# A change to a kernel

A Trainium2 kernel in Tile for eight cores. Each change is traced through the code before it is run; then its result is given, and at the end why.

## The inputs

From the reference program:

~~~python
kernel_name = 'mk_sandwich_d1_jaxref_r4_2e5e98'
~~~

The reference program's inputs, by name, type and shape, before any split over the cores:

~~~text
L0_attn_hidden: bfloat16 [8, 512, 256]
L0_attn_norm1_w: bfloat16 [256]
L0_attn_norm2_w: bfloat16 [256]
L0_attn_g_wq: bfloat16 [256, 256]
L0_attn_g_kv_down: bfloat16 [256, 64]
L0_attn_g_k_up: bfloat16 [64, 64]
L0_attn_g_v_up: bfloat16 [64, 64]
L0_attn_g_wo: bfloat16 [256, 256]
L0_attn_l_wq: bfloat16 [256, 256]
L0_attn_l_wk: bfloat16 [256, 64]
L0_attn_l_wv: bfloat16 [256, 64]
L0_attn_l_wo: bfloat16 [256, 256]
L0_ffn_gate_w: bfloat16 [256, 8]
L0_ffn_w1: bfloat16 [8, 256, 1024]
L0_ffn_w2: bfloat16 [8, 1024, 256]
L0_ffn_w3: bfloat16 [8, 256, 1024]
~~~

## The kernel

This version passes the check below. Parts that the changes do not touch are left out, as marked.

~~~python
from contextlib import ExitStack
import numpy as np
import ml_dtypes
from concourse import mybir
import concourse.bass as bass
from concourse.replica_groups import (
    PhysicalAddress,
    get_dma_mask_from_physical,
    logical_to_physical_core_id,
)
F = mybir.dt.float32
R = mybir.dt.float32r
B = mybir.dt.bfloat16
ALU = mybir.AluOpType
ACT = mybir.ActivationFunctionType
AX = mybir.AxisListType
CORES = ("core_a", "core_b", "hbm")
def input_shard_spec():
    return {"L0_attn_hidden": (CORES, None, None)}
def _consts():
    r = np.arange(128)
    f = np.zeros((128, 512), np.float32)
# ... lines 23 to 30 left out
    for li, base in enumerate((1e6, 1e4)):
# ... lines 32 to 35 left out
        for d in range(16):
            tab[d] = c[d // 2]
            tab[16 + d] = -s[d // 2] if d % 2 == 0 else s[d // 2]
        tabs[:, 512 * li : 512 * li + 512] = np.tile(tab, (4, 1))
    k = np.arange(128)[:, None]
    q = np.arange(192)[None, :]
    m = np.zeros((128, 1002), np.float32)
    m[:, 1000] = np.arange(128) + 1
# ... lines 44 to 46 left out
    m[:, 704:832] = np.eye(128)
    m[:, 832:992] = np.arange(1, 161)[None]
    m[:, 992:1000] = np.arange(8)[None]
    m[:, 320:448] = ((q >= k) & (q - k < 64))[:, :128]
    m[:, 0:128] = (q[:, :128] >= k)
    m[:, 128:320] = (q >= k) & (q - k < 64)
    return f, sel, tabs, m.astype(ml_dtypes.bfloat16)
def kernel(tc, ins, outs):
# ... lines 55 to 60 left out
    I = {k[3:]: v for k, v in ins.items()}
    G, V, S, T = nc.gpsimd, nc.vector, nc.scalar, nc.tensor
    with ExitStack() as es:
        P = es.enter_context(tc.sbuf_pool(name="sb", bufs=1))
        pid = nc.sync.partition_id()
        D = es.enter_context(tc.tile_pool(name="dr", bufs=1, space=bass.MemoryType.DRAM))
        NCH = 2
        CW = 4 // NCH
        every = D.tile([NCH, 8, 128 * CW, 256], B, name="every", addr_space="Local")
        cc = es.enter_context(tc.collective(replica_groups=[list(range(8))], shared_outs=[every[:]], sems=NCH))
        x = P.tile([128, 4, 256], B, name="x")
        mk = P.tile([128, 1002], B, name="mk")
        w1 = P.tile([128, 8, 2, 1024], B, name="w1")
        w3 = P.tile([128, 8, 2, 1024], B, name="w3")
        w2 = P.tile([128, 8, 8, 256], B, name="w2")
        gw_b = P.tile([128, 2, 8], B, name="gw_b")
        bias = P.tile([128, 4], F, name="bias")
        tmp4 = P.tile([128, 4], F, name="tmp4")
        tmp4b = P.tile([128, 4], F, name="tmp4b")
        h = P.tile([128, 4, 256], F, name="h")
        xn = P.tile([128, 4, 256], F, name="xn")
        xsb = P.tile([128, 4, 256], B, name="xsb")
        posm = P.tile([128, 4, 8], F, name="posm")
        pg = P.tile([128, 2, 4, 8], B, name="pg")
        iop = P.tile([128, 2], F, name="iop")
        scr = D.tile([8, 2, 512], B, name="scr", addr_space="Local")
        yo = P.tile([128, 4, 256], B, name="yo")
        fl = P.tile([128, 8], F, name="fl")
        good = P.tile([128, 8], F, name="good")
        flag = P.tile([1, 1], mybir.dt.int32, name="flag")
        V.memset(bias[:, 0:1], 1e-5)
        V.memset(bias[:, 1:2], 1e-6)
        V.memset(bias[:, 2:3], -4.0)
        V.memset(bias[:, 3:4], 1e-11)
        V.memset(fl[:], 0.0)
        def attention(safe):
            with ExitStack() as ph:
                attention_body(safe, ph)
        def attention_body(safe, ph):
            sfx = "r" if safe else ""
            Q = ph.enter_context(tc.sbuf_pool(name="at" + sfx, bufs=1))
            Q2 = ph.enter_context(tc.sbuf_pool(name="at2" + sfx, bufs=2))
            PS = ph.enter_context(tc.psum_pool(name="ps" + sfx, bufs=1))
            big = lambda: PS.tile([128, 2, 512], F, name="big", tag="big", bufs=2)
            side = {}
            def side_pool(name):
                if side:
                    side["cm"].__exit__(None, None, None)
                side["cm"] = tc.psum_pool(name=name + sfx, bufs=1, reuse_waits="tile")
                side["pool"] = side["cm"].__enter__()
            side_pool("ac0")
            ph.callback(lambda: side["cm"].__exit__(None, None, None))
            acc = lambda: side["pool"].tile([128, 512], F, name="acc", tag="acc", bufs=2)
            third = lambda: side["pool"].tile([128, 2, 512], F, name="third", tag="third", bufs=1)
            ndt = lambda: PS.tile([128, 512], F, name="nd", tag="nd", bufs=2)
            wm = Q.tile([128, 128], B, name="wm")
            V.memset(wm[:], 0.5)
            identF = Q.tile([128, 128], F, name="identF")
            ib0 = Q.tile([128, 128], B, name="ib0")
# ... lines 120 to 123 left out
            xv = I["attn_hidden"][0].rearrange("(t p) d -> p t d", p=128)
            if not safe:
                nc.sync.dma_start(out=x[:, 0:2], in_=xv[:, 0:2])
                S.dma_start(out=x[:, 2:4], in_=xv[:, 2:4])
            kvd_b = Q.tile([128, 2, 64], B, name="kvd_b")
            nc.sync.dma_start(out=kvd_b[:], in_=I["attn_g_kv_down"][:, :].rearrange("(k p) n -> p k n", p=128))
            wq_b = Q.tile([128, 2, 2, 256], B, name="wq_b")
            S.dma_start(out=wq_b[:, 0], in_=I["attn_g_wq"][:, :].rearrange("(k p) n -> p k n", p=128))
            nw = Q.tile([128, 2, 2], B, name="nw")
            nc.sync.dma_start(out=nw[:, 0, :], in_=I["attn_norm1_w"][:].rearrange("(k p) -> p k", p=128))
            up_b = Q.tile([64, 2, 64], B, name="up_b")
            nc.sync.dma_start(out=up_b[:, 0, :], in_=I["attn_g_k_up"][:, :])
            nc.sync.dma_start(out=up_b[:, 1, :], in_=I["attn_g_v_up"][:, :])
            cs = Q.tile([128, 384], R, name="cs")
            G.dma_start(out=cs[:], in_=cf_d[:, 128:512])
            tabs = Q.tile([128, 2, 512], F, name="tabs")
            S.dma_start(out=tabs[:, 0], in_=ctab_d[:, 0:512])
            sel = Q.tile([32, 5, 128], R, name="sel")
# ... lines 142 to 145 left out
            wo_b = Q.tile([128, 2, 2, 256], B, name="wo_b")
# ... lines 147 to 151 left out
            lkv_b = Q.tile([128, 2, 2, 64], B, name="lkv_b")
# ... lines 153 to 163 left out
            nwf = Q.tile([128, 2, 2], F, name="nwf")
            wqc = Q.tile([128, 2, 4, 2, 128], R, name="wqc")
            kupv = Q.tile([64, 256], R, name="kupv")
            kvdT = Q.tile([64, 256], R, name="kvdT")
            wkv = Q.tile([128, 2, 256], R, name="wkv")
            wkc = Q.tile([128, 2, 128], R, name="wkc")
            wv = Q.tile([128, 2, 64], R, name="wv")
            wo = Q.tile([128, 2, 2, 256], R, name="wo")
            vp = Q.tile([128, 2, 4, 4, 48], B, name="vp")
            onp = Q.tile([128, 48], B, name="onp")
# ... lines 174 to 176 left out
            G.tensor_copy(kupv[:, 192:256], vp[0:64, 0, 0, 0:2, 0:32])
            def warm(n, where=acc):
                if not safe:
                    ps = where()
                    for _ in range(n):
                        T.matmul(ps[:], wm[:], wm[:].unsqueeze(1).to_broadcast([128, 4, 128]), start=True, stop=True)
            def rotcols(dst, src):
                d = dst.rearrange("p a n (h c) -> p a n h c", h=2)
                G.tensor_copy(d[:, :, :, 0], src)
                dr = d[:, :, :, 1].rearrange("p a n (i two) -> p a n i two", two=2)
                sr = src.rearrange("p a n (i two) -> p a n i two", two=2)
                for w in range(2):
                    G.tensor_copy(dr[:, :, :, :, w], sr[:, :, :, :, 1 - w])
            def wq_build(li):
                rotcols(
                    wqc[:, li].rearrange("p t k (g c) -> p t (k g) c", g=4),
                    wq_b[:, li].rearrange("p k (g t d) -> p t (k g) d", g=4, t=4),
                )
            def v4(ap):
                return ap.rearrange("p (a g c) -> p a g c", a=1, g=4)
            epsI = Q.tile([128, 128], R, name="epsI")
# ... lines 198 to 202 left out
            mv = Q.tile([128, 4, 2], F, name="ln0_mv")
            nm = Q.tile([128, 4], F, name="nm")
            eb = Q.tile([128, 4], F, name="eb")
            ebr = Q.tile([128, 4, 128], R, name="ebr")
            rv = Q.tile([128, 4], F, name="rv")
            rstd = Q.tile([128, 4], F, name="rstd0")
            def pair_stats(out, ins):
                sts = [Q2.tile([128, V.BN_STATS_DIM], F, name="bnst%d" % i, tag="bnst%d" % i) for i in range(len(ins))]
                for st, a in zip(sts, ins):
                    V.bn_stats(out=st[:], in_=a)
                for st, o in zip(sts, out):
                    V.bn_aggr(out=o, in_=st[:])
# ... lines 215 to 224 left out
            def late_setup():
                rsq(rstd[:], mv[:, :, 1], bias[:, 0:1], tmp4[:])
                for t in range(4):
                    G.tensor_scalar(h[:, t], xn[:, t], rstd[:, t : t + 1], None, ALU.mult)
            onerow = am = None
            if safe:
                onerow = Q.tile([128, 128], R, name="onerow")
                am = Q.tile([128, 3, 128], F, name="am")
# ... lines 233 to 239 left out
            def row_maxima(li, qcr, t):
                cols = Q.tile([128, 4, 128], F, name="mxc", tag="mxc")
                V.memset(cols[:], 0.0)
                for i in range(4):
                    for g in range(4):
# ... lines 245 to 249 left out
                        sm = Q2.tile([128, 512], F, name="sm", tag="sm", bufs=1)
# ... lines 251 to 259 left out
                negmax = Q.tile([128, 512], R, name="negmax", tag="negmax")
                V.tensor_scalar(negmax[:], pt[:], -1.0, None, ALU.mult)
                return negmax
            EXP = dict(func=ACT.Exp, bias=0.0 if safe else bias[:, 2:3], scale=0.25)
            def fold_kv():
                pk = fold[:, 0]
                for kt in range(2):
                    T.matmul(pk[0:64, 128 * kt : 128 * kt + 128], kvd_b[:, kt], ib0[:], start=True, stop=True)
                S.activation(out=kvdT[:], in_=pk[0:64, 0:256], func=ACT.Copy)
            def fold_kv2():
                pw = fold[:, 1]
                for kt in range(2):
                    T.matmul(pw[:, 256 * kt : 256 * kt + 256], kvdT[:, 128 * kt : 128 * kt + 128], kupv[:], start=True, stop=True)
                S.activation(out=wkv[:].rearrange("p k c -> p (k c)"), in_=pw, func=ACT.Copy)
            def xt_half(li, xt, src, half):
                one = li == 1 and half == 0
                pa = acc() if half == 0 else ndt()
# ... lines 277 to 287 left out
            def layer(li, xt, h, tail):
                tab = tabs[:, li]
                qcr = Q.tile([128, 5, 512], R, name="qc", tag="qc")
# ... lines 291 to 296 left out
                def qproj(t):
                    for kt in range(2):
                        T.matmul(qb[t], wqc[:, li, t, kt], xt[:, kt], start=kt == 0, stop=kt == 1)
                def square(t):
                    sq = Q2.tile([128, 512], R, name="sq", tag="sq", bufs=3)
                    S.activation(out=sq[:], in_=kb[:] if t == 4 else qb[t], func=ACT.Square)
                    return sq
                def epssq(dst):
                    for u in range(4):
                        T.matmul(dst[:, 128 * u : 128 * u + 128], ebr[:, u], epsI[:], start=u == 0, stop=False, skip_group_check=True)
                def meansq(dst, t, sq, last):
                    off = 128 - 4 * t
                    T.matmul(dst, zsum[:, off : off + 128], sq[:], start=False, stop=last, skip_group_check=True)
                def rsqrt_rows(ss, nm):
                    rt = Q.tile([32, 512], F, name="rt" + nm)
                    rs = Q.tile([32, 512], R, name="rs" + nm)
                    S.activation(out=rt[:], in_=ss[0:32], func=ACT.Ln, bias=bias[0:32, 1:2])
                    S.activation(out=rs[:], in_=rt[:], func=ACT.Exp, scale=-0.5)
                    return rs
                def bcast(t, rs):
                    bc = acc()
                    T.matmul(bc[:], sel[0:20, t], rs[0:20], start=True, stop=True)
                    return bc
                def rope(t):
                    V.tensor_mul(qcr[:, t], qb[t], tab)
# ... lines 322 to 325 left out
                kc = Q2.tile([128, 512], R, name="kc", bufs=1)
# ... lines 327 to 365 left out
                at = Q.tile([128, 2, 512], R, name="at", tag="at")
                wid = (512, 384, 256, 128) if li == 0 else (192, 192, 192, 128)
                segs = ((0,), (1,), (2, 3)) if li == 0 else ((0, 1), (2, 3))
                NS = len(segs)
                nd = {}
                negmax = {}
                def score(t, si, blk, pt, buf):
                    js = segs[si]
                    if safe and si == 0 and blk == 0:
                        negmax[t] = row_maxima(li, qcr, t)
                    sc = buf()
                    o = 0
                    for j in js:
                        for b in range(2):
                            r = slice(64 * blk + 32 * b, 64 * blk + 32 * b + 32)
                            T.matmul(sc[:, b, o : o + wid[j]], qcr[r, 4, 128 * j : 128 * j + 128], qcr[r, t, 128 * j : 128 * j + wid[j]], start=True, stop=not safe)
                            if safe:
                                T.matmul(sc[:, b, o : o + wid[j]], onerow[r, :], negmax[t][r, 128 * j : 128 * j + wid[j]], start=False, stop=True)
                        o += wid[j]
                    S.activation(out=pt[:, 2 * blk : 2 * blk + 2, 0:o], in_=sc[:, :, 0:o], **EXP)
                def mask(si, pt):
                    js = segs[si]
                    if li == 0 and len(js) == 1:
                        pm, m = pt[:, :, 0:128], mk[:, 0:128].unsqueeze(1).to_broadcast([128, 4, 128])
                    elif li == 0:
                        pm = pt[:].rearrange("p g (u c) -> p g u c", u=2)[:, :, :, 0:128]
                        m = mk[:, 0:128].unsqueeze(1).unsqueeze(1).to_broadcast([128, 4, 2, 128])
                    elif si == 0:
                        pm = pt[:].rearrange("p g (u c) -> p g u c", u=2)
                        m = mk[:, 128:320].unsqueeze(1).unsqueeze(1).to_broadcast([128, 4, 2, 192])
                    else:
                        pm, m = pt[:, :, 0:320], mk[:, 128:448].unsqueeze(1).to_broadcast([128, 4, 320])
                    V.tensor_mul(pm, pm, m)
                def pv(t, si, pt, i):
                    pr, tt = t // 2, t % 2
                    if (tt, si, i) == (0, 0, 0):
                        nd[pr] = (ndt(), ndt())
                    lo = 16 if tt == 0 else 0
                    o = 0
                    for j in segs[si]:
                        q0, w = 128 * j, wid[j]
                        for g in range(4):
                            lhs = vp[:, li, j, g, lo : lo + 32] if i == 1 else onp[:, lo : lo + 32]
                            T.matmul(nd[pr][i][32 * g : 32 * g + 32, q0 : q0 + w], lhs, pt[:, g, o : o + w], start=(tt, j) == (0, 0), stop=(tt, j) == (1, 3), skip_group_check=True)
                        o += w
                lds = [Q2.tile([128, 512], F, name="ld", tag="ld", bufs=2) for _ in range(2)]
                def guard(pr):
                    if not safe:
                        V.tensor_reduce(out=fl[:, 2 * li + pr : 2 * li + pr + 1], in_=lds[pr][:], axis=AX.X, op=ALU.max, apply_absolute_value=True)
                def finish(pr, c0, c1, part=3):
                    den, num = nd[pr]
                    ld = lds[pr]
                    c = slice(c0, c1)
                    if part & 1:
                        nd["rec"] = rec = Q2.tile([128, 512], F, name="rec", bufs=1)
                        S.activation(out=ld[:, c], in_=den[:, c], func=ACT.Ln)
                        S.activation(out=rec[:, c], in_=ld[:, c], func=ACT.Exp, scale=-1.0)
                    rec = nd["rec"]
                    if part == 3:
                        V.tensor_mul(at[:, pr, c], num[:, c], rec[:, c])
                    elif part == 1:
                        V.tensor_copy(at[:, pr, c], num[:, c])
                    else:
                        V.tensor_mul(at[:, pr, c], at[:, pr, c].bitcast(F), rec[:, c])
                LAG = 0 if safe else 2
                steps = [(t, si) for t in range(4) for si in range(NS)]
                pts = {}
                bufs = [big, big, big if safe else third]
                if not safe:
                    side_pool("th%d" % li)
                def scale(t):
                    bc = third()[:, 0] if t == 1 else ndt()[:]
                    T.matmul(bc, sel[0:20, t], rsb[0:20], start=True, stop=True)
                    V.tensor_mul(qcr[:, t], qc[:, t], bc)
                for n in range(len(steps) + LAG):
                    old = steps[n - LAG] if n >= LAG else None
                    if n < len(steps):
                        t, si = steps[n]
                        pt = pts[n] = Q2.tile([128, 4, 512 if li == 0 else 384], B, name="pt", tag="pt", bufs=2 if safe else 4)
                        for blk in range(2):
                            score(t, si, blk, pt, bufs[(2 * n + blk) % 3])
                            if n + blk == 0 and not safe:
                                rsb = rsqrt_rows(ssb, "b")
                        if n == 0 and not safe:
                            scale(1)
                        mask(si, pt)
                        if n == 0 and not safe:
                            scale(2)
                            scale(3)
                    if old:
                        pv(*old, pts[n - LAG], 0)
                        pv(*old, pts[n - LAG], 1)
                        if old == (1, NS - 1):
                            finish(0, 0, 512, 1)
                        if old == steps[2 * NS]:
                            finish(0, 0, 512, 2)
                            guard(0)
                        if old == (3, NS - 2):
                            finish(1, 0, 256)
                if not safe:
                    side_pool("ac%d" % (li + 1))
                def project(half):
                    po = acc()
                    for t2 in range(2):
                        t = 2 * half + t2
                        for pr in range(2):
                            T.matmul(po[:, 256 * t2 : 256 * t2 + 256], at[:, pr, 128 * t : 128 * t + 128], wo[:, li, pr], start=pr == 0, stop=pr == 1)
                    return po
                pos = [project(0)]
                finish(1, 256, 512)
                pos.append(project(1))
                for half in range(2):
                    sl = slice(2 * half, 2 * half + 2)
                    V.tensor_add(h[:, sl], h[:, sl], pos[half][:].rearrange("p (t d) -> p t d", t=2))
                tail(0)
                if li == 0:
                    guard(1)
                tail(1)
                return guard
            ENG = {mybir.EngineType.PE, mybir.EngineType.Activation, mybir.EngineType.DVE}
            with tc.manual_schedule(engines=ENG):
                warm(8)
                xt0 = Q.tile([128, 2, 512], R, name="xt", tag="xt")
                fold = big()
                fold_kv()
                xt_half(0, xt0, xn, 0)
                fold_kv2()
                warm(2)
                xt_half(0, xt0, xn, 1)
                warm(3)
                nxt = {}
                ss1 = Q.tile([128, 4], F, name="ss1")
                sqj = Q.tile([128, 256], B, name="sqj")
                eb1 = Q.tile([128, 4], F, name="eb1")
                def to_layer1(half):
                    if half == 0:
                        nxt["xt"] = Q.tile([128, 2, 512], R, name="xt", tag="xt")
                    xt_half(1, nxt["xt"], h, half)
                    sl = slice(2 * half, 2 * half + 2)
                    for t in range(2 * half, 2 * half + 2):
                        if half == 0:
                            S.activation(out=sqj[:], in_=h[:, t], func=ACT.Square, scale=1.0 / 16.0, accum_out=ss1[:, t : t + 1])
                        else:
                            V.scalar_tensor_tensor(sqj[:], h[:, t], 1.0 / 256.0, h[:, t], ALU.mult, ALU.mult, accum_out=ss1[:, t : t + 1])
                    G.tensor_scalar(eb1[:, sl], ss1[:, sl], 1e-6, None, ALU.add)
                    G.tensor_copy(ebr[:, sl], eb1[:, sl].unsqueeze(2).to_broadcast([128, 2, 128]))
                G.tensor_copy(nwf[:, 1], nw[:, 1])
                layer(0, xt0, h, to_layer1)
                wq_build(1)
                for kt in range(2):
                    rotcols(v4(wkc[:, kt]), v4(lkv_b[:, 0, kt]))
                G.tensor_copy(wv[:], lkv_b[:, 1])
                G.tensor_copy(wo[:, 1], wo_b[:, 1])
                lnw = {k: Q.tile([128, 4, 2] if k[:2] == "mv" else [128, 4], F, name="ln" + k) for k in ("mv1", "mv2", "r1", "r2", "n1", "n2", "t1", "t2")}
                xm = Q.tile([128, 4, 256], F, name="xm", tag="qc")
                xsT = Q.tile([128, 2, 2, 256], R, name="xsT", tag="xt")
                gw = Q.tile([128, 2, 8], R, name="gw")
                G.tensor_copy(gw[:], gw_b[:])
                def stats_half(src, which, half):
                    mv, r, n, tm = (lnw[k + which] for k in ("mv", "r", "n", "t"))
                    sl = slice(2 * half, 2 * half + 2)
                    ts = (2 * half, 2 * half + 1)
                    pair_stats([mv[:, t, :] for t in ts], [src[:, t, :] for t in ts])
                    S.activation(out=tm[:, sl], in_=mv[:, sl, 1], func=ACT.Ln, bias=bias[:, 0:1])
                    S.activation(out=r[:, sl], in_=tm[:, sl], func=ACT.Exp, scale=-0.5)
                def shift_half(which, half):
                    mv, r, n, tm = (lnw[k + which] for k in ("mv", "r", "n", "t"))
                    sl = slice(2 * half, 2 * half + 2)
                    G.tensor_scalar(n[:, sl], mv[:, sl, 0], -1.0, None, ALU.mult)
                    G.tensor_mul(n[:, sl], n[:, sl], r[:, sl])
                    for t in range(2 * half, 2 * half + 2):
                        S.activation(out=xm[:, t], in_=x[:, t], func=ACT.Identity, bias=lnw["n1"][:, t : t + 1])
                def residual_half(half):
                    for t in range(2 * half, 2 * half + 2):
                        V.scalar_tensor_tensor(h[:, t], h[:, t], lnw["r1"][:, t : t + 1], xm[:, t], ALU.mult, ALU.add)
                def norm_half(half):
                    for t in range(2 * half, 2 * half + 2):
                        V.tensor_scalar(xn[:, t], h[:, t], lnw["mv2"][:, t, 0:1], lnw["r2"][:, t : t + 1], ALU.subtract, ALU.mult)
                        G.tensor_copy(xsb[:, t], xn[:, t])
                def trans_half(half):
                    ps = acc()
                    for kt in range(2):
                        for t in range(2):
                            T.transpose(ps[:, 256 * kt + 128 * t : 256 * kt + 128 * t + 128], xn[:, 2 * half + t, 128 * kt : 128 * kt + 128], ident)
                    S.activation(out=xsT[:, half], in_=ps[:].rearrange("p (k c) -> p k c", k=2), func=ACT.Copy)
                def half_done(half):
                    stats_half(h, "1", half)
                    shift_half("1", half)
                G.tensor_copy(iop[:], mk[:, 1000:1002])
                guard1 = layer(1, nxt["xt"], h, half_done)
                residual_half(0)
                stats_half(h, "2", 0)
                residual_half(1)
                stats_half(h, "2", 1)
                norm_half(0)
                trans_half(0)
                norm_half(1)
                trans_half(1)
                pl = acc()
                for t in range(4):
                    for kt in range(2):
                        T.matmul(pl[:, 8 * t : 8 * t + 8], xsT[:, t // 2, kt, 128 * (t % 2) : 128 * (t % 2) + 128], gw[:, kt], start=kt == 0, stop=kt == 1)
                mx = Q.tile([128, 4, 8], F, name="mx")
                mi = Q.tile([128, 4, 8], mybir.dt.uint32, name="mi")
                lg = Q.tile([128, 4, 8], F, name="lg")
                guard1(1)
                V.tensor_copy(lg[:], pl[:, 0:32].rearrange("p (t e) -> p t e", t=4))
                for t in range(4):
                    V.max(out=mx[:, t], in_=lg[:, t])
                for t in range(4):
                    V.max_index(out=mi[:, t], in_max=mx[:, t], in_values=lg[:, t])
                mif = Q.tile([128, 4, 2], F, name="mif")
                V.tensor_copy(mif[:], mi[:, :, 0:2])
                iota8 = mk[:, 992:1000].unsqueeze(1).to_broadcast([128, 4, 8])
                oh1 = Q.tile([128, 4, 8], F, name="oh1")
                oh2 = Q.tile([128, 4, 8], F, name="oh2")
                V.tensor_tensor(oh1[:], iota8, mif[:, :, 0:1].to_broadcast([128, 4, 8]), ALU.is_equal)
                V.tensor_tensor(oh2[:], iota8, mif[:, :, 1:2].to_broadcast([128, 4, 8]), ALU.is_equal)
                selb = Q.tile([128, 4, 8], B, name="selb")
                V.tensor_add(selb[:], oh1[:], oh2[:])
                pp = acc()
                T.matmul(pp[:, 0:32], mk[:, 448:576], selb[:].rearrange("p t e -> p (t e)"), start=True, stop=False, skip_group_check=True)
                for u in range(3):
                    T.matmul(pp[:, 8 * u + 8 : 32].rearrange("p (t e) -> p t e", e=8), mk[:, 576:704], selb[:, u : u + 1].to_broadcast([128, 3 - u, 8]), start=False, stop=u == 2, skip_group_check=True)
                dl = Q.tile([128, 4, 1], F, name="dl")
                V.tensor_sub(dl[:], mx[:, :, 1:2], mx[:, :, 0:1])
                S.activation(out=dl[:], in_=dl[:], func=ACT.Exp)
                V.scalar_tensor_tensor(posm[:], pp[:, 0:32].rearrange("p (t e) -> p t e", t=4), 1.0, selb[:], ALU.add, ALU.mult)
                g1 = Q.tile([128, 4, 1], F, name="g1")
                G.tensor_scalar(g1[:], dl[:], 1.0, None, ALU.add)
                V.reciprocal(g1[:], g1[:])
                G.tensor_mul(dl[:], dl[:], g1[:])
                G.tensor_mul(oh1[:], oh1[:], g1[:].to_broadcast([128, 4, 8]))
                G.tensor_mul(oh2[:], oh2[:], dl[:].to_broadcast([128, 4, 8]))
                G.tensor_add(pg[:, 1], oh1[:], oh2[:])
        def rsq(out, in_, beps, tmp, scale=1.0):
            S.activation(out=tmp, in_=in_, func=ACT.Ln, bias=beps, scale=scale)
            S.activation(out=out, in_=tmp, func=ACT.Exp, scale=-0.5)
        def raise_flag(W2, PA):
            V.tensor_reduce(out=fl[:, 4:5], in_=posm[:], axis=AX.XY, op=ALU.max)
            V.tensor_scalar(good[:, 0:4], fl[:, 0:4], 20.0, None, ALU.is_le)
            V.tensor_scalar(good[:, 4:5], fl[:, 4:5], 160.5, None, ALU.is_le)
            one = W2.tile([128, 1], F, name="one", bufs=1)
            V.memset(one[:], 1.0)
            ps = PA.tile([128, 257], F, name="yp", tag="m", bufs=2)
            T.matmul(ps[0:1, 0:5], one[:], good[:, 0:5], start=True, stop=True)
            fs = W2.tile([1, 1], F, name="fs", bufs=1)
            V.tensor_reduce(out=fs[:], in_=ps[0:1, 0:5], axis=AX.X, op=ALU.add)
            V.tensor_copy(flag[:], fs[:])
        def experts(safe):
            with ExitStack() as xs:
                experts_body(safe, xs)
        def experts_body(safe, xs):
            sfx = "r" if safe else ""
            W2 = xs.enter_context(tc.sbuf_pool(name="wk" + sfx, bufs=2, reuse_waits="tile"))
            PA = xs.enter_context(tc.psum_pool(name="pa" + sfx, bufs=1))
            oacc = [PA.tile([128, 2, 256], F, name="oacc%d" % i) for i in range(2)]
            CAP = 160
            ib = mk[:, 704:832]
            def combine(ct, yb, first, last):
                for t in range(4):
                    T.matmul(oacc[t // 2][:, t % 2], ct[:, 128 * t : 128 * t + 128], yb[:], start=first and t % 2 == 0, stop=last, skip_group_check=True)
            def window():
                xgs, hts, cts = {}, {}, {}
                rows = W2.tile([128, 8, 2, 512], B, name="rows", bufs=1)
                rowq = W2.tile([128, 2, 2, 512], B, name="rowq", bufs=1)
                def gather(e):
                    oh = W2.tile([128, 4, CAP], B, name="oh", tag="oh", bufs=3)
                    for t in range(4):
                        V.tensor_scalar(oh[:, t], mk[:, 832:992], posm[:, t, e : e + 1], None, ALU.is_equal)
                    xg = PA.tile([128, 2, CAP], F, name="xg", tag="m", bufs=2)
                    for kt in range(2):
                        for t in range(4):
                            T.matmul(xg[:, kt], xsb[:, t, 128 * kt : 128 * kt + 128], oh[:, t], start=t == 0, stop=t == 3)
                    xgs[e] = W2.tile([128, 2, CAP], B, name="xgb", tag="xgb", bufs=3)
                    S.activation(out=xgs[e][:], in_=xg[:], func=ACT.Copy)
                def spread():
                    G.tensor_copy(pg[:, 0], posm[:])
                    tp = PA.tile([64, 128], B, name="tp", tag="m", bufs=2)
                    T.transpose(tp[:], pg[:].rearrange("p w t e -> p (w t e)"), ib)
                    tps = W2.tile([64, 128], B, name="tps", bufs=1)
                    S.activation(out=tps[:], in_=tp[:], func=ACT.Copy)
                    for w in range(2):
                        nc.sync.dma_start(out=scr[:, w].rearrange("e (t c) -> t e c", t=4), in_=tps[32 * w : 32 * w + 32, :])
                    for e0, e1 in ((0, 1), (1, 4)):
                        nc.sync.dma_start(out=rows[:, e0:e1], in_=scr[e0:e1].rearrange("(a e) w c -> a e w c", a=1).to_broadcast([128, e1 - e0, 2, 512]))
                    for k in range(4):
                        nc.sync.dma_start(
                            out=rowq[32 * k : 32 * k + 32].rearrange("p q w c -> p q (w c)"),
                            in_=scr[:].rearrange("(a q k) w c -> k a q (w c)", a=1, k=4)[k].to_broadcast([32, 2, 1024]),
                        )
                    nc.sync.dma_start(out=rows[:, 4:8], in_=scr[4:8].rearrange("(a e) w c -> a e w c", a=1).to_broadcast([128, 4, 2, 512]))
                def up(e):
                    hT = hts[e] = W2.tile([128, 8, CAP], B, name="hT", tag="hT", bufs=8)
                    for f0 in (0, 3, 6):
                        nf = min(3, 8 - f0)
                        pa = PA.tile([128, 3, CAP], F, name="pa", tag="pa", bufs=2)
                        pb = PA.tile([128, 3, CAP], F, name="pb", tag="pb", bufs=2)
                        for dst, w in ((pa, w1), (pb, w3)):
                            for f in range(nf):
                                for kt in range(2):
                                    c0 = 128 * (f0 + f)
                                    T.matmul(dst[:, f], w[:, e, kt, c0 : c0 + 128], xgs[e][:, kt], start=kt == 0, stop=kt == 1)
                        sa = W2.tile([128, 3, CAP], B, name="sa")
                        S.activation(out=sa[:, 0:nf], in_=pa[:, 0:nf], func=ACT.Silu)
                        V.tensor_mul(hT[:, f0 : f0 + nf], sa[:, 0:nf], pb[:, 0:nf])
                def gated(row, col):
                    ct = W2.tile([128, 512], B, name="ct", tag="ct", bufs=3)
                    V.scalar_tensor_tensor(ct[:], row[:, 0], iop[:, col : col + 1], row[:, 1], ALU.is_equal, ALU.mult)
                    return ct
                def down(e):
                    ct = gated(rows[:, e], 0)
                    yp = PA.tile([128, 256], F, name="yp", tag="m", bufs=2)
                    for f in range(8):
                        T.matmul(yp[:], hts[e][:, f, 0:128], w2[:, e, f], start=f == 0, stop=f == 7)
                    yb = W2.tile([128, 256], B, name="yb")
                    S.activation(out=yb[:], in_=yp[:], func=ACT.Copy)
                    return ct, yb
                def down_rest(q):
                    ct = gated(rowq[:, q], 1)
                    yp = PA.tile([128, 256], F, name="yp", tag="m", bufs=2)
                    for f in range(8):
                        for k in range(4):
                            T.matmul(yp[32 * k : 32 * k + 32, :], hts[4 * q + k][:, f, 128:160], w2[:, 4 * q + k, f], start=f == 0, stop=f == 7, skip_group_check=True)
                    yb = W2.tile([128, 256], B, name="yb")
                    S.activation(out=yb[:], in_=yp[:], func=ACT.Copy)
                    return ct, yb
                gather(0)
                spread()
                gather(1)
                up(0)
                todo = []
                for e in range(8):
# ... lines 699 to 704 left out
                    if todo:
                        combine(*todo.pop(0), e == 1 and not safe, False)
                    todo.append(down(e))
                    if e == 2 and not safe:
                        raise_flag(W2, PA)
                    if e in (4, 7):
                        todo.append(down_rest(e // 5))
                while todo:
                    a = todo.pop(0)
                    combine(*a, False, not todo and not safe)
            tc.keep_in_program_order(S.preload_act_table_set("silu_and_others"))
            if not safe:
                with tc.manual_schedule(engines={mybir.EngineType.PE}):
                    window()
            else:
                zt = W2.tile([128, 512], B, name="zt", bufs=1)
                V.memset(zt[:], 0.0)
                for i in range(2):
                    T.matmul(oacc[i][:].rearrange("p t d -> p (t d)"), zt[:, 0:128], zt[:], start=True, stop=False, skip_group_check=True)
                with tc.For_i(0, 4):
                    window()
                    V.tensor_scalar(posm[:], posm[:], -float(CAP), None, ALU.add)
            mv3 = W2.tile([128, 4, 2], F, name="mv3")
            rs3 = W2.tile([128, 4], F, name="rs3")
            nm3 = W2.tile([128, 4], F, name="nm3")
            for c in range(2):
                sl = slice(2 * c, 2 * c + 2)
                for t in range(2 * c, 2 * c + 2):
                    st = W2.tile([128, V.BN_STATS_DIM], F, name="bnst")
                    V.bn_stats(out=st[:], in_=oacc[t // 2][:, t % 2])
                    V.bn_aggr(out=mv3[:, t, :], in_=st[:])
                rsq(rs3[:, sl], mv3[:, sl, 1], bias[:, 0:1], tmp4[:, sl])
            tc.no_sync_barrier()
            for c in range(2):
                sl = slice(2 * c, 2 * c + 2)
                V.scalar_tensor_tensor(nm3[:, sl], mv3[:, sl, 0], -1.0, rs3[:, sl], ALU.mult, ALU.mult)
                for t in range(2 * c, 2 * c + 2):
                    S.activation(out=xn[:, t], in_=oacc[t // 2][:, t % 2], func=ACT.Identity, scale=rs3[:, t : t + 1], bias=nm3[:, t : t + 1])
                    V.tensor_add(yo[:, t], xn[:, t], h[:, t])
        attention(False)
        experts(False)
# ... lines 746 to 749 left out
        for arm in tc.SwitchCoreId([mybir.EngineType.Pool]):
# ... lines 751 to 754 left out
            if r:
                for c in range(NCH):
# ... lines 757 to 763 left out
                    )
            else:
                cc.wait_entry_barrier(synchronizes=[every[:]])
                n = sum(
# ... lines 768 to 778 left out
~~~

## The check

Each version is built for the chip and then run in the instruction-level simulator with its race detector on. The run must end, and the outputs must be finite and agree with the reference within bounds. A version can fail by a data race, a semaphore race, a deadlock, NaN or inf, wrong values, a read of memory that it has not written, or a refusal by the build. The simulator fills memory that was never written with NaN and refuses most reads of bytes that still belong to an earlier tile. Tile gives a tile its slot at its first write; tiles of one tag take their slots in the order in which the code first writes them, while other ready work may be reordered; a deadlock over slots is found when the kernel is built.

## Change 1, to the kernel above

~~~diff
--- before.py
+++ after.py
@@ -85,6 +85,10 @@
         iop = P.tile([128, 2], F, name="iop")
         scr = D.tile([8, 2, 512], B, name="scr", addr_space="Local")
         yo = P.tile([128, 4, 256], B, name="yo")
+        oh1 = P.tile([128, 4, 8], F, name="oh1")
+        oh2 = P.tile([128, 4, 8], F, name="oh2")
+        dl = P.tile([128, 4, 1], F, name="dl")
+        g1 = P.tile([128, 4, 1], F, name="g1")
         fl = P.tile([128, 8], F, name="fl")
         good = P.tile([128, 8], F, name="good")
         flag = P.tile([1, 1], mybir.dt.int32, name="flag")
@@ -417,10 +421,12 @@
                     ld = lds[pr]
                     c = slice(c0, c1)
                     if part & 1:
-                        nd["rec"] = rec = Q2.tile([128, 512], F, name="rec", bufs=1)
+                        if pr == 0 or c0 == 0:
+                            nd["rec", pr] = Q2.tile([128, 512], F, name="rec%d" % pr, tag=("rec", "kc")[pr], bufs=1)
+                        rec = nd["rec", pr]
                         S.activation(out=ld[:, c], in_=den[:, c], func=ACT.Ln)
                         S.activation(out=rec[:, c], in_=ld[:, c], func=ACT.Exp, scale=-1.0)
-                    rec = nd["rec"]
+                    rec = nd["rec", pr]
                     if part == 3:
                         V.tensor_mul(at[:, pr, c], num[:, c], rec[:, c])
                     elif part == 1:
@@ -457,11 +463,13 @@
                         pv(*old, pts[n - LAG], 1)
                         if old == (1, NS - 1):
                             finish(0, 0, 512, 1)
-                        if old == steps[2 * NS]:
+                        if li == 0 and old == steps[2 * NS]:
                             finish(0, 0, 512, 2)
                             guard(0)
                         if old == (3, NS - 2):
                             finish(1, 0, 256)
+                            if li == 1:
+                                finish(0, 0, 512, 2)
                 if not safe:
                     side_pool("ac%d" % (li + 1))
                 def project(half):
@@ -474,9 +482,17 @@
                 pos = [project(0)]
                 finish(1, 256, 512)
                 pos.append(project(1))
+                if li == 1:
+                    warm(9, ndt)
                 for half in range(2):
                     sl = slice(2 * half, 2 * half + 2)
-                    V.tensor_add(h[:, sl], h[:, sl], pos[half][:].rearrange("p (t d) -> p t d", t=2))
+                    if li == 0:
+                        V.tensor_add(h[:, sl], h[:, sl], pos[half][:].rearrange("p (t d) -> p t d", t=2))
+                    else:
+                        for t2 in range(2):
+                            t = 2 * half + t2
+                            V.scalar_tensor_tensor(h[:, t], pos[half][:, 256 * t2 : 256 * t2 + 256], 1.0, h[:, t], ALU.mult, ALU.add, accum_out=lnw["s1"][:, t : t + 1])
+                            S.activation(out=sqj[:], in_=h[:, t], func=ACT.Square, scale=1.0 / 16.0, accum_out=lnw["q1"][:, t : t + 1])
                 tail(0)
                 if li == 0:
                     guard(1)
@@ -516,31 +532,34 @@
                     rotcols(v4(wkc[:, kt]), v4(lkv_b[:, 0, kt]))
                 G.tensor_copy(wv[:], lkv_b[:, 1])
                 G.tensor_copy(wo[:, 1], wo_b[:, 1])
-                lnw = {k: Q.tile([128, 4, 2] if k[:2] == "mv" else [128, 4], F, name="ln" + k) for k in ("mv1", "mv2", "r1", "r2", "n1", "n2", "t1", "t2")}
-                xm = Q.tile([128, 4, 256], F, name="xm", tag="qc")
+                lnw = {k: Q.tile([128, 4, 2] if k[:2] == "mv" else [128, 4], F, name="ln" + k) for k in ("mv2", "s1", "q1", "r1", "r2", "n1", "n2", "t1", "t2")}
                 xsT = Q.tile([128, 2, 2, 256], R, name="xsT", tag="xt")
                 gw = Q.tile([128, 2, 8], R, name="gw")
                 G.tensor_copy(gw[:], gw_b[:])
-                def stats_half(src, which, half):
-                    mv, r, n, tm = (lnw[k + which] for k in ("mv", "r", "n", "t"))
+                def rstd_half(which, var, half):
                     sl = slice(2 * half, 2 * half + 2)
-                    ts = (2 * half, 2 * half + 1)
-                    pair_stats([mv[:, t, :] for t in ts], [src[:, t, :] for t in ts])
-                    S.activation(out=tm[:, sl], in_=mv[:, sl, 1], func=ACT.Ln, bias=bias[:, 0:1])
-                    S.activation(out=r[:, sl], in_=tm[:, sl], func=ACT.Exp, scale=-0.5)
-                def shift_half(which, half):
-                    mv, r, n, tm = (lnw[k + which] for k in ("mv", "r", "n", "t"))
+                    S.activation(out=lnw["t" + which][:, sl], in_=var, func=ACT.Ln, bias=bias[:, 0:1])
+                    S.activation(out=lnw["r" + which][:, sl], in_=lnw["t" + which][:, sl], func=ACT.Exp, scale=-0.5)
+                def var_half(half):
                     sl = slice(2 * half, 2 * half + 2)
-                    G.tensor_scalar(n[:, sl], mv[:, sl, 0], -1.0, None, ALU.mult)
-                    G.tensor_mul(n[:, sl], n[:, sl], r[:, sl])
-                    for t in range(2 * half, 2 * half + 2):
-                        S.activation(out=xm[:, t], in_=x[:, t], func=ACT.Identity, bias=lnw["n1"][:, t : t + 1])
+                    V.scalar_tensor_tensor(lnw["t1"][:, sl], lnw["s1"][:, sl], -1.0 / 65536.0, lnw["s1"][:, sl], ALU.mult, ALU.mult)
+                    V.tensor_add(lnw["t1"][:, sl], lnw["t1"][:, sl], lnw["q1"][:, sl])
+                    rstd_half("1", lnw["t1"][:, sl], half)
+                    G.tensor_scalar(lnw["n1"][:, sl], lnw["s1"][:, sl], -1.0 / 256.0, None, ALU.mult)
+                    G.tensor_mul(lnw["n1"][:, sl], lnw["n1"][:, sl], lnw["r1"][:, sl])
                 def residual_half(half):
                     for t in range(2 * half, 2 * half + 2):
-                        V.scalar_tensor_tensor(h[:, t], h[:, t], lnw["r1"][:, t : t + 1], xm[:, t], ALU.mult, ALU.add)
+                        V.scalar_tensor_tensor(h[:, t], h[:, t], lnw["r1"][:, t : t + 1], x[:, t], ALU.mult, ALU.add)
+                def stats_half(half):
+                    ts = (2 * half, 2 * half + 1)
+                    pair_stats([lnw["mv2"][:, t, :] for t in ts], [h[:, t, :] for t in ts])
+                    rstd_half("2", lnw["mv2"][:, ts[0] : ts[1] + 1, 1], half)
                 def norm_half(half):
-                    for t in range(2 * half, 2 * half + 2):
-                        V.tensor_scalar(xn[:, t], h[:, t], lnw["mv2"][:, t, 0:1], lnw["r2"][:, t : t + 1], ALU.subtract, ALU.mult)
+                    t0, t1 = 2 * half, 2 * half + 1
+                    V.scalar_tensor_tensor(lnw["n2"][:, t1 : t1 + 1], lnw["mv2"][:, t1, 0:1], -1.0, lnw["r2"][:, t1 : t1 + 1], ALU.mult, ALU.mult)
+                    S.activation(out=xn[:, t1], in_=h[:, t1], func=ACT.Identity, scale=lnw["r2"][:, t1 : t1 + 1], bias=lnw["n2"][:, t1 : t1 + 1])
+                    V.tensor_scalar(xn[:, t0], h[:, t0], lnw["mv2"][:, t0, 0:1], lnw["r2"][:, t0 : t0 + 1], ALU.subtract, ALU.mult)
+                    for t in (t0, t1):
                         G.tensor_copy(xsb[:, t], xn[:, t])
                 def trans_half(half):
                     ps = acc()
@@ -548,15 +567,12 @@
                         for t in range(2):
                             T.transpose(ps[:, 256 * kt + 128 * t : 256 * kt + 128 * t + 128], xn[:, 2 * half + t, 128 * kt : 128 * kt + 128], ident)
                     S.activation(out=xsT[:, half], in_=ps[:].rearrange("p (k c) -> p k c", k=2), func=ACT.Copy)
-                def half_done(half):
-                    stats_half(h, "1", half)
-                    shift_half("1", half)
                 G.tensor_copy(iop[:], mk[:, 1000:1002])
-                guard1 = layer(1, nxt["xt"], h, half_done)
+                guards = layer(1, nxt["xt"], h, var_half)
                 residual_half(0)
-                stats_half(h, "2", 0)
+                stats_half(0)
                 residual_half(1)
-                stats_half(h, "2", 1)
+                stats_half(1)
                 norm_half(0)
                 trans_half(0)
                 norm_half(1)
@@ -567,9 +583,10 @@
                         T.matmul(pl[:, 8 * t : 8 * t + 8], xsT[:, t // 2, kt, 128 * (t % 2) : 128 * (t % 2) + 128], gw[:, kt], start=kt == 0, stop=kt == 1)
                 mx = Q.tile([128, 4, 8], F, name="mx")
                 mi = Q.tile([128, 4, 8], mybir.dt.uint32, name="mi")
-                lg = Q.tile([128, 4, 8], F, name="lg")
-                guard1(1)
-                V.tensor_copy(lg[:], pl[:, 0:32].rearrange("p (t e) -> p t e", t=4))
+                lg = pl[:, 0:32].rearrange("p (t e) -> p t e", t=4)
+                warm(4)
+                guards(0)
+                guards(1)
                 for t in range(4):
                     V.max(out=mx[:, t], in_=lg[:, t])
                 for t in range(4):
@@ -577,8 +594,6 @@
                 mif = Q.tile([128, 4, 2], F, name="mif")
                 V.tensor_copy(mif[:], mi[:, :, 0:2])
                 iota8 = mk[:, 992:1000].unsqueeze(1).to_broadcast([128, 4, 8])
-                oh1 = Q.tile([128, 4, 8], F, name="oh1")
-                oh2 = Q.tile([128, 4, 8], F, name="oh2")
                 V.tensor_tensor(oh1[:], iota8, mif[:, :, 0:1].to_broadcast([128, 4, 8]), ALU.is_equal)
                 V.tensor_tensor(oh2[:], iota8, mif[:, :, 1:2].to_broadcast([128, 4, 8]), ALU.is_equal)
                 selb = Q.tile([128, 4, 8], B, name="selb")
@@ -587,20 +602,21 @@
                 T.matmul(pp[:, 0:32], mk[:, 448:576], selb[:].rearrange("p t e -> p (t e)"), start=True, stop=False, skip_group_check=True)
                 for u in range(3):
                     T.matmul(pp[:, 8 * u + 8 : 32].rearrange("p (t e) -> p t e", e=8), mk[:, 576:704], selb[:, u : u + 1].to_broadcast([128, 3 - u, 8]), start=False, stop=u == 2, skip_group_check=True)
-                dl = Q.tile([128, 4, 1], F, name="dl")
                 V.tensor_sub(dl[:], mx[:, :, 1:2], mx[:, :, 0:1])
                 S.activation(out=dl[:], in_=dl[:], func=ACT.Exp)
                 V.scalar_tensor_tensor(posm[:], pp[:, 0:32].rearrange("p (t e) -> p t e", t=4), 1.0, selb[:], ALU.add, ALU.mult)
-                g1 = Q.tile([128, 4, 1], F, name="g1")
-                G.tensor_scalar(g1[:], dl[:], 1.0, None, ALU.add)
-                V.reciprocal(g1[:], g1[:])
-                G.tensor_mul(dl[:], dl[:], g1[:])
-                G.tensor_mul(oh1[:], oh1[:], g1[:].to_broadcast([128, 4, 8]))
-                G.tensor_mul(oh2[:], oh2[:], dl[:].to_broadcast([128, 4, 8]))
-                G.tensor_add(pg[:, 1], oh1[:], oh2[:])
+                for t in range(4):
+                    G.tensor_scalar(h[:, t], h[:, t], lnw["n1"][:, t : t + 1], None, ALU.add)
         def rsq(out, in_, beps, tmp, scale=1.0):
             S.activation(out=tmp, in_=in_, func=ACT.Ln, bias=beps, scale=scale)
             S.activation(out=out, in_=tmp, func=ACT.Exp, scale=-0.5)
+        def gates():
+            G.tensor_scalar(g1[:], dl[:], 1.0, None, ALU.add)
+            V.reciprocal(g1[:], g1[:])
+            G.tensor_mul(dl[:], dl[:], g1[:])
+            G.tensor_mul(oh1[:], oh1[:], g1[:].to_broadcast([128, 4, 8]))
+            G.tensor_mul(oh2[:], oh2[:], dl[:].to_broadcast([128, 4, 8]))
+            G.tensor_add(pg[:, 1], oh1[:], oh2[:])
         def raise_flag(W2, PA):
             V.tensor_reduce(out=fl[:, 4:5], in_=posm[:], axis=AX.XY, op=ALU.max)
             V.tensor_scalar(good[:, 0:4], fl[:, 0:4], 20.0, None, ALU.is_le)
@@ -691,6 +707,8 @@
                     S.activation(out=yb[:], in_=yp[:], func=ACT.Copy)
                     return ct, yb
                 gather(0)
+                if not safe:
+                    gates()
                 spread()
                 gather(1)
                 up(0)
@@ -717,6 +735,7 @@
                 with tc.manual_schedule(engines={mybir.EngineType.PE}):
                     window()
             else:
+                gates()
                 zt = W2.tile([128, 512], B, name="zt", bufs=1)
                 V.memset(zt[:], 0.0)
                 for i in range(2):
~~~

### Trace

1. Hunks in order.
 - `oh1`, `oh2`, `dl`, `g1` move from pool `Q` to the kernel-wide pool `P`.
 - `finish`: one `rec` per `pr`, stored at `nd["rec", pr]`; `pr` 1 takes tag `kc`, one buffer.
 - Step loop: in layer 1, part 2 of `finish(0)` moves to `(3, NS-2)` and `guard(0)` leaves the loop.
 - `layer` tail: `warm(9, ndt)` uses PSUM tag `nd`; layer 1's residual add gains `accum_out` sums `s1` and `q1`.
 - Norm helpers: `xm` and `mv1` go; `var_half`, `rstd_half` and a new `stats_half` arrive; one of two `xn` blocks per half moves to ScalarE.
 - Router: `lg` becomes a view of PSUM tile `pl`; `warm(4)` and `guards(0)` are added.
 - `h += n1` on GpSimd ends attention; the gate arithmetic becomes `gates()`, called in experts.

2. Tag `kc`. Does `rec1` overwrite a live `kc`? First writes run kc(layer 0), rec1(layer 0), kc(layer 1), rec1(layer 1). `kc` is local to `layer`; its use lies in left-out lines before `at`. The printed code after that (`score`, `scale`, `pv`, `finish`, `project`) names `qcr`, `qc`, `rsb`, `vp`, never `kc`. So rec1's first write, in `finish(1, 0, 256)`, waits on readers issued earlier. Its last reader, `finish(1, 256, 512)`, comes before layer 1's kc in program order. No cycle over the single slot. Both tiles are 512 four-byte columns.

3. Dictionary keys and columns. Calls for layer 1, NS=2: `finish(0,0,512,1)` at old=(1,1) makes `nd["rec",0]`; `finish(1,0,256)` at old=(3,0) makes `nd["rec",1]`; `finish(0,0,512,2)` follows and reads key 0, all 512 columns written. `finish(1,256,512)` has c0=256, makes no tile, writes columns 256:512 and reads only those. Every read column has been written. With the old single `nd["rec"]`, the moved part 2 would have read rec of pair 1; the new key prevents that. Layer 0 still scales at `steps[2 * NS]` = (2,0).

4. Does `project(0)` see an unscaled pair 0? It comes after the loop, and the scaling was issued at old=(3,0), n=8 of 0..9 with LAG 2, or n=6 with LAG 0. The tracked write of `at[:, 0]` orders it. The numerator slots were already freed by the part 1 copy and Ln, so `ndt()` for pair 1 is unaffected.

5. `warm(9, ndt)`. Slots: layer 1's pair 1 holds both `nd` buffers. The warm tile takes the slot of den, whose last reader is the Ln in `finish(1, 256, 512)`, issued on ScalarE before. `project(1)` already sits behind that finish on PE, so PE waits for something that waits on nothing later. `var_half` needs no `nd` tile. In the safe arm `warm` allocates nothing. Nobody reads the warm data, and it is in a different bank from `pos`.

6. Layer 1 residual. `lnw` and `sqj` exist before `layer(1)`; `layer(0)` takes the other branch. The operand `pos[half]` is the only PSUM input, so the rule of one PSUM tensor input per VectorE instruction, given in the Trainium skill's page "PSUM — Partial Sum Buffer", holds. `s1` is the row sum of 256 new h values; the existing layer-0 use of `accum_out` on the same instruction also supplies a sum. `q1` sums (h/16)², that is mean of h². VectorE order is four adds, then t1 for half 0; ScalarE order is four Squares, then Ln. The Squares wait for adds and t1 waits for Squares, so manual order has no cycle. Accumulators are fp32; the bf16 `sqj` is only discarded output.

7. Variance. `t1 = s1 * (-1/65536) * s1` is minus mean squared, since 256² = 65536. Adding `q1` gives the variance; Ln runs in place on t1 with the 1e-5 bias, then Exp at -0.5 gives r1. fp32 cancellation is small unless the mean dwarfs the spread. `n1 = -s1/256 * r1`, the old shift. The arithmetic agrees.

8. Missing shift: `residual_half` computes h*r1 + x, without n1. Is the second normalisation wrong? n1 is constant along each row, so the variance is unchanged and h minus mean is unchanged; `xn` is the same. The final `V.tensor_add(yo, xn, h)` does need it, and the closing loop adds n1 to all four blocks. Those GpSimd ops come after the last attention reads of h, and Tile orders them against the earlier VectorE and ScalarE reads and the later add. `x` in bf16 was DMA-loaded and is not rewritten by the printed lines. The shift is restored exactly once per arm; the safe arm rewrites h in `late_setup`.

9. `norm_half`: n2 for t1 is -mean*r2, then Identity(r2*h + n2) equals the other block's subtract-and-multiply. Both pointers are `[128,1]` fp32. n2 is written before it is read. t2 and r2 are filled by `rstd_half`, the variance slice being `[128,2]`, columns 0:2 then 2:4. Each half of `xn` is whole before its transposes.

10. `lg` in PSUM. With `acc` at two buffers after `side_pool("ac2")`: pos0 A, pos1 B, trans0 A, trans1 B, pl A, warm B, pp A or B. Does pp hit live logits? If it takes A, its slot waits for `max_index`, which is issued before the `selb` that pp's matmul itself needs; no cycle. Warm writes B while VectorE reads A, and B's earlier reader is the ScalarE copy before pl. In the safe arm pp takes B. `V.max` has one PSUM input, and `max_index` has `mx` in SBUF plus one PSUM input. fp32 reads at 32-byte offsets are aligned.

11. Guards. `lds` are two tiles with `bufs=2` per layer, so layer 1's survive to `guards(0)` and `guards(1)`; both are fully written, 512 columns each. They fill fl columns 2 and 3 before `raise_flag`. Good.

12. `gates()`. `oh1`, `oh2`, `dl` are written in attention into `P`, alive after `Q` closes. In the normal arm the call precedes `spread()`, whose transpose reads all of `pg`. In the safe arm it runs once before the loop, not inside, so the in-place products are not applied four times; attention(True) has rewritten oh1, oh2 and dl first. GpSimd touches no PSUM here. Tile's tracking covers the GpSimd–VectorE hops.

13. Removed `xm` leaves tag `qc` to its other users; `mv1` and the old `lg` have no remaining printed reader. Growth is a few hundred bytes in `P`, matched by removals in `Q`.

14. No fault found. The riskiest new access is rec1 in the slot of `kc`, closed by kc's scope ending before `at` and by the first-write order; next is the delayed n1, closed by the last GpSimd loop. The remaining doubt is left-out code and a builder check on the PSUM max reads. The forecast is a pass.

Verdict before the run: it passes the check (chance of passing: 87 in 100).

### Result

The version passed the check.

## Why change 1 passed

A near version read memory that it had not written, or went out of bounds:

~~~text
concourse.bass_interp.WorkerFailure: Worker process crashed during simulation: 1 (exit code 1), 2 (exit code 1), 3 (exit code 1), 4 (exit code 1), 5 (exit code 1), 6 (exit code 1), 7 (exit code 1), 8 (exit code 1)
Worker 1 raised RuntimeError: Attempt to read data for sbuf tensor rec_1078 (id: 130) accessed memory that's potentially conflicting with
- rec_996 (line 424, id: 127)
~~~

From that version to this one:

~~~diff
--- before.py
+++ after.py
@@ -422,8 +422,10 @@
                     c = slice(c0, c1)
                     if part & 1:
-                        nd["rec"] = rec = Q2.tile([128, 512], F, name="rec", bufs=1)
+                        if pr == 0 or c0 == 0:
+                            nd["rec", pr] = Q2.tile([128, 512], F, name="rec%d" % pr, tag=("rec", "kc")[pr], bufs=1)
+                        rec = nd["rec", pr]
                         S.activation(out=ld[:, c], in_=den[:, c], func=ACT.Ln)
                         S.activation(out=rec[:, c], in_=ld[:, c], func=ACT.Exp, scale=-1.0)
-                    rec = nd["rec"]
+                    rec = nd["rec", pr]
                     if part == 3:
                         V.tensor_mul(at[:, pr, c], num[:, c], rec[:, c])
~~~

The call at risk is the delayed `finish(0, 0, 512, 2)` in layer 1, which now follows `finish(1, 0, 256)`. It needs the reciprocal of pair 0, all 512 columns. The line `rec = nd["rec", pr]` returns pair 0's own tile, and tag `("rec", "kc")[pr]` puts pair 1's tile in another slot, so pair 0's stays live.

The near version has the same moved call but one key and one slot. There `finish(1, 0, 256)` rebinds `nd["rec"]` to a new tile and writes columns 0:256 only. Part 2 then reads 0:512, and columns 256:512 still belong to the earlier tile. That fits "rec_1078" against "rec_996"; the message does not name the layer or columns, but every other printed read of a `rec` tile covers only columns just written in that tile, so the two are pair 1's and pair 0's tiles of layer 1. Columns 0:256 would also have held the wrong pair's reciprocal (not run).

The deciding rule is the check's refusal to read bytes of an earlier tile, stated with the check and in the message. In layer 1 of the first kernel, part 2 ran at `steps[2 * NS]`, (2, 0), before `finish(1, 0, 256)` at (3, 0), so `nd["rec"]` still named pair 0's tile.

On a chip. No chip run of this version is shown, and a pass in the simulator leaves that open.

The trace in hindsight. The forecast was right. Step 3 decided it: it ran layer 1's `finish` calls in order, found that every read column had been written, and foresaw that the single `nd["rec"]` would have given part 2 pair 1's tile. Step 2 rests partly on the left-out lines that use `kc`, and steps 8 and 12 on unprinted calls of `late_setup` and `attention(True)`. The pass settles, for the simulator, the build's acceptance of `V.max` and `V.max_index` on `pl` in PSUM and the sharing of tag `kc`. No second fault was named.

To carry over. When a deferred read of a scratch tile moves past another call of the helper that allocates it, check which tile the stored name then gives, and that the tile is written over the whole range read and still owns its slot.
